# A change to a kernel

A Trainium2 kernel in Tile. Each change is traced through the code before it is run; then its result is given, and at the end why.

## The inputs

From the reference program:

~~~python
kernel_name = 'mk_gnn_resnorm_d4_gnn_r8_561e7b'
~~~

The reference program's inputs, by name, type and shape:

~~~text
x: float32 [12500, 16]
src: int32 [412500]
dst: int32 [412500]
edge_attr_16: float32 [412500, 16]
edge_type_8: int32 [412500]
L0_gnn_edge_emb: float32 [8, 256]
L0_gnn_w_ih: float32 [48, 16]
L0_gnn_w_hh: float32 [48, 16]
L0_gnn_b_ih: float32 [48]
L0_gnn_b_hh: float32 [48]
L1_gnn_We: float32 [16, 256]
L1_gnn_be: float32 [256]
L1_gnn_bias: float32 [16]
L2_gnn_W1: float32 [8, 16, 16]
L2_gnn_root1: float32 [16, 16]
L2_gnn_b1: float32 [16]
L2_gnn_W2: float32 [8, 16, 16]
L2_gnn_root2: float32 [16, 16]
L2_gnn_b2: float32 [16]
L3_gnn_W1: float32 [64, 32]
L3_gnn_b1: float32 [64]
L3_gnn_W2: float32 [16, 64]
L3_gnn_b2: float32 [16]
~~~

## The kernel

This version passes the check below.

~~~python
from contextlib import ExitStack
import concourse.bass as bass
import concourse.tile as tile
from concourse import mybir
from concourse._compat import with_exitstack
from concourse.masks import make_identity
F32 = mybir.dt.float32
BF16 = mybir.dt.bfloat16
F16 = mybir.dt.float16
I32 = mybir.dt.int32
AF = mybir.ActivationFunctionType
OP = mybir.AluOpType
AX = mybir.AxisListType
PSUM = bass.MemoryType.PSUM
P = 128
D = 16
R = 8
LO = 8
NBLK = 13
NHP = NBLK * P
NPAD = NHP * LO
NH = 1564
NBANK = 4
HB = NH // NBANK
NG = NBLK * LO
CB = NHP // 4
T = 104
G = 8
LN_EPS = 1e-5
@with_exitstack
def gnn_kernel(ctx: ExitStack, tc: tile.TileContext, a: dict, out: bass.AP):
    nc = tc.nc
    nch = a["src"].shape[0] // (P * T)
    n_nodes = out.shape[0]
    const = ctx.enter_context(tc.tile_pool(name="const", bufs=1))
    state = ctx.enter_context(tc.tile_pool(name="state", bufs=1))
    dram = ctx.enter_context(tc.tile_pool(name="dram", bufs=1, space=bass.MemoryType.DRAM))
    ident = const.tile([P, P], F32, name="ident")
    make_identity(nc, ident)
    iota_h = const.tile([P, NH], F16, name="iota_h")
    iota8 = const.tile([P, LO], F32, name="iota8")
    with tc.tile_pool(name="iota", bufs=1) as work:
        iota_i = work.tile([P, NH], I32, name="iota_i")
        nc.gpsimd.iota(iota_i, pattern=[[1, NH]], base=0, channel_multiplier=0)
        nc.vector.tensor_copy(iota_h, iota_i)
        nc.vector.tensor_copy(iota8, iota_i[:, :LO])
    zeros = const.tile([P, 512], BF16, name="zeros")
    nc.vector.memset(zeros, 0.0)
    eps = const.tile([P, 1], F32, name="eps")
    nc.vector.memset(eps, LN_EPS)
    part_i = const.tile([P, 1], I32, name="part_i")
    nc.gpsimd.iota(part_i, pattern=[[0, 1]], base=0, channel_multiplier=1)
    part_lo = const.tile([P, 1], I32, name="part_lo")
    nc.vector.tensor_scalar(part_lo, part_i, 4, None, op0=OP.logical_shift_right)
    part_f = const.tile([P, 1], F32, name="part_f")
    nc.vector.tensor_copy(part_f, part_lo)
    mean_m = const.tile([P, LO, D], F32, name="mean_m")
    nc.vector.tensor_scalar(
        mean_m, iota8[:, :, None].to_broadcast([P, LO, D]), part_f, 1.0 / D, op0=OP.is_equal, op1=OP.mult
    )
    mean_m = mean_m.rearrange("p l f -> p (l f)")
    mid_ctx = ctx.enter_context(ExitStack())
    src = state.tile([P, nch * T], I32, name="src")
    dst = state.tile([P, nch * T], I32, name="dst")
    sum_t = state.tile([P, NHP], F32, name="sum_t")
    dis = state.tile([P, NG], F32, name="dis")
    x3 = state.tile([P, NG, D], F32, name="x3")
    mid = mid_ctx.enter_context(tc.tile_pool(name="mid", bufs=1))
    typ = mid.tile([P, nch * T], I32, name="typ")
    src_typ = mid.tile([P, nch * T], I32, name="src_typ")
    norm = mid.tile([P, nch * T], F32, name="norm")
    for n, (to, name) in enumerate(((src, "src"), (typ, "edge_type_8"), (dst, "dst"))):
        eng = (nc.sync, nc.scalar)[n % 2]
        eng.dma_start(
            to.rearrange("p (c t) -> p c t", t=T), a[name].rearrange("(c p t) -> p c t", p=P, t=T)
        )
    nc.vector.scalar_tensor_tensor(src_typ, src, float(R), typ, op0=OP.mult, op1=OP.add)
    def edges(arr, iv):
        return arr[:, bass.ds(iv * T, T)]
    def diagonal(name, w, cols, pool=const):
        to = pool.tile([P, LO, cols], F32, name=name, bufs=1)
        nc.vector.memset(to, 0.0)
        for l in range(LO):
            (nc.sync, nc.scalar)[l % 2].dma_start(to[l * D : (l + 1) * D, l, :], w)
        return to
    def flat(w):
        return w.rearrange("p l c -> p (l c)")
    def column(name, w, j=0):
        to = const.tile([P, 1], F32, name=name)
        nc.sync.dma_start(to, w[:, j : j + 1])
        return to
    gates_i = [flat(diagonal(f"w_ih{j}", a["w_ih_t"][:, j * D : (j + 1) * D], D)) for j in range(3)]
    gates_h = [flat(diagonal(f"w_hh{j}", a["w_hh_t"][:, j * D : (j + 1) * D], D)) for j in range(3)]
    b_ih = [column(f"b_ih{j}", a["b_ih"], j) for j in range(3)]
    b_hh = [column(f"b_hh{j}", a["b_hh"], j) for j in range(3)]
    b_rz = []
    for j in range(2):
        both = const.tile([P, 1], F32, name=f"b_rz{j}")
        nc.vector.tensor_add(both, b_ih[j], b_hh[j])
        b_rz.append(both)
    l1_bias = column("l1_bias", a["l1_bias"])
    l2_b1 = column("l2_b1", a["l2_b1"])
    l2_b2 = column("l2_b2", a["l2_b2"])
    l3_b1 = column("l3_b1", a["l3_b1"])
    root1 = flat(diagonal("root1", a["l2_root1"], D))
    root2 = flat(diagonal("root2", a["l2_root2"], D))
    with_be = const.tile([P, LO, 2 * D], F32, name="with_be")
    nc.vector.memset(with_be, 0.0)
    nc.vector.tensor_copy(with_be[:, :, :D], ident.rearrange("p (l f) -> p l f", f=D))
    for l in range(LO):
        (nc.sync, nc.scalar)[l % 2].dma_start(with_be[l * D : (l + 1) * D, l, D:], a["l1_be"])
    w1_3 = const.tile([P, 4, P], F32, name="w1_3")
    nc.vector.memset(w1_3, 0.0)
    for j in range(4):
        for s in range(2):
            for v in range(2):
                k = (s ^ v) * D
                (nc.sync, nc.scalar)[v].dma_start(
                    w1_3[32 * j + s * D : 32 * j + (s + 1) * D, j, v * 64 : (v + 1) * 64],
                    a["l3_w1_t"][k : k + D, :],
                )
    w2_3 = const.tile([P, 2 * D], F32, name="w2_3")
    nc.vector.memset(w2_3, 0.0)
    for v in range(2):
        nc.sync.dma_start(w2_3[v * 64 : (v + 1) * 64, v * D : (v + 1) * D], a["l3_w2_t"])
    b2_3 = const.tile([P, D], F32, name="b2_3")
    nc.sync.dma_start(b2_3, a["l3_b2"].to_broadcast([P, D]))
    def rows_of(dst_rows, src_t, psum):
        for b0 in range(0, NBLK, 4):
            n = min(4, NBLK - b0)
            tp = psum.tile([P, 4, P], F32, name="tp", bufs=2)
            for b in range(n):
                nc.tensor.transpose(tp[:, b, :], src_t[:, (b0 + b) * P : (b0 + b + 1) * P], ident)
            nc.scalar.copy(dst_rows[:, b0 * P : (b0 + n) * P], tp[:, :n, :].rearrange("p b f -> p (b f)"))
    def layer_norm_t(y, s, work, psum):
        for c in range(0, NHP, CB):
            cols = slice(c, c + CB)
            mean = psum.tile([P, CB], F32, name="ln_mean")
            nc.tensor.matmul(mean, mean_m, s[:, cols], start=True, stop=True)
            d = work.tile([P, CB], F32, name="ln_d")
            nc.vector.tensor_sub(d, s[:, cols], mean)
            sq = work.tile([P, CB], F32, name="ln_sq")
            nc.vector.tensor_mul(sq, d, d)
            var = psum.tile([P, CB], F32, name="ln_var")
            nc.tensor.matmul(var, mean_m, sq, start=True, stop=True)
            sd = work.tile([P, CB], F32, name="ln_sd")
            nc.scalar.activation(sd, var, AF.Sqrt, bias=eps)
            inv = work.tile([P, CB], F32, name="ln_inv")
            nc.vector.reciprocal(inv, sd)
            nc.vector.tensor_mul(y[:, cols], d, inv)
    def bc(v):
        return v[:, :, None].to_broadcast([P, NG, D])
    def layer_norm_rows(y, s, work):
        m = work.tile([P, NG], F32, name="lr_m")
        nc.vector.tensor_reduce(m, s, AX.X, OP.add)
        nc.vector.tensor_scalar(m, m, 1.0 / D, None, op0=OP.mult)
        d = work.tile([P, NG, D], F32, name="lr_d")
        nc.vector.tensor_sub(d, s, bc(m))
        sq = work.tile([P, NG, D], F32, name="lr_sq")
        nc.vector.tensor_mul(sq, d, d)
        v = work.tile([P, NG], F32, name="lr_v")
        nc.vector.tensor_reduce(v, sq, AX.X, OP.add)
        sd = work.tile([P, NG], F32, name="lr_sd")
        nc.scalar.activation(sd, v, AF.Sqrt, bias=eps, scale=1.0 / D)
        inv = work.tile([P, NG], F32, name="lr_inv")
        nc.vector.reciprocal(inv, sd)
        nc.vector.tensor_mul(y, d, bc(inv))
    def by_type_table(name, x_t, w, work, psum):
        tab = dram.tile([NPAD * R, D], F32, name=name)
        view = tab.rearrange("(b p r) m -> b p (r m)", p=P, r=LO * R)
        half = LO // 2 * R * D
        for b in range(NBLK):
            row = work.tile([P, 2, half], F32, name="tab_row", bufs=3)
            for h in range(2):
                ps = psum.tile([P, half], F32, name="tab_ps", bufs=2)
                nc.tensor.matmul(
                    ps, x_t[:, b * P : (b + 1) * P], flat(w)[:, h * half : (h + 1) * half], start=True, stop=True
                )
                nc.scalar.copy(row[:, h, :], ps)
            nc.sync.dma_start(view[b], row.rearrange("p h c -> p (h c)"))
        return tab
    def open_sum(psum, name="acc"):
        acc = psum.tile([P, NBANK, 512], F32, name=name, bufs=1)
        for b in range(NBANK):
            nc.tensor.matmul(acc[:, b, :HB], zeros[:, :P], zeros[:, :HB], start=True, stop=False, skip_group_check=True)
        return acc
    def close_sum(acc, to):
        for b in range(NBANK):
            nc.tensor.matmul(acc[:, b, :HB], zeros[:, :P], zeros[:, :HB], start=False, stop=True, skip_group_check=True)
        nc.vector.memset(to[:, NH:], 0.0)
        for b in range(NBANK):
            if b % 2:
                nc.scalar.copy(to[:, b * HB : (b + 1) * HB], acc[:, b, :HB])
            else:
                nc.vector.tensor_copy(to[:, b * HB : (b + 1) * HB], acc[:, b, :HB])
    def split(idx, hi, lo, work):
        hi_i = work.tile([P, T], I32, name="hi_i")
        nc.vector.tensor_scalar(hi_i, idx, 3, None, op0=OP.logical_shift_right)
        nc.vector.tensor_copy(hi, hi_i)
        lo_i = work.tile([P, T], I32, name="lo_i")
        nc.vector.tensor_scalar(lo_i, idx, LO - 1, None, op0=OP.bitwise_and)
        nc.vector.tensor_copy(lo, lo_i)
    def gather(to, tab, idx, t):
        nc.gpsimd.indirect_dma_start(
            out=to, out_offset=None, in_=tab, in_offset=bass.IndirectOffsetOnAxis(ap=idx[:, t : t + 1], axis=0)
        )
    def one_hot(work, name, value, n, bufs=3):
        oh = work.tile([P, n], BF16, name=name, bufs=bufs)
        nc.vector.tensor_scalar(oh, iota_h[:, :n], value, None, op0=OP.is_equal)
        return oh
    def add_messages(acc, msg, hi, lo, work):
        lo_oh = work.tile([P, G, LO], BF16, name="lo_oh")
        nc.vector.tensor_tensor(
            lo_oh,
            lo[:, :, None].to_broadcast([P, G, LO]),
            iota8[:, None, :].to_broadcast([P, G, LO]),
            op=OP.is_equal,
        )
        p0 = work.tile([P, G, D], BF16, name="part0")
        nc.scalar.copy(p0, msg)
        r1 = work.tile([P, G, D], F32, name="rest1")
        nc.vector.tensor_sub(r1, msg, p0)
        p1 = work.tile([P, G, D], BF16, name="part1")
        nc.scalar.copy(p1, r1)
        p2 = work.tile([P, G, D], BF16, name="part2")
        nc.vector.tensor_sub(p2, r1, p1)
        placed = []
        for k, part in enumerate((p0, p1, p2)):
            st = work.tile([P, G, LO, D], BF16, name=f"placed{k}")
            nc.vector.tensor_tensor(
                st,
                lo_oh[:, :, :, None].to_broadcast([P, G, LO, D]),
                part[:, :, None, :].to_broadcast([P, G, LO, D]),
                op=OP.mult,
            )
            placed.append(st)
        for t in range(G):
            hi_oh = one_hot(work, "hi_oh", hi[:, t : t + 1], NH, bufs=4)
            for st in placed:
                for b in range(NBANK):
                    nc.tensor.matmul(
                        acc[:, b, :HB],
                        st[:, t].rearrange("p l f -> p (l f)"),
                        hi_oh[:, b * HB : (b + 1) * HB],
                        start=False,
                        stop=False,
                        skip_group_check=True,
                    )
    def over_chunks(stages, name):
        with tc.tile_pool(name=name + "_pipe", bufs=1) as pipe_pool:
            tc.For_i_pipelined(stages, 0, nch, pool=pipe_pool, unroll=2, name=name)
    x0_t = mid.tile([P, NHP], F32, name="x0_t")
    x1_t = mid.tile([P, NHP], F32, name="x1_t")
    x2_t = mid.tile([P, NHP], F32, name="x2_t")
    with tc.tile_pool(name="n0", bufs=2) as work, tc.tile_pool(name="n0p", bufs=2, space=PSUM) as psum:
        x_rows = work.tile([P, NBLK, LO * D], F32, name="x_rows", bufs=1)
        nc.sync.dma_start(x_rows, a["x"].rearrange("(b p l) m -> p b (l m)", p=P, l=LO))
        rows_of(x0_t, x_rows.rearrange("p b f -> p (b f)"), psum)
        w_0 = diagonal("w_0", a["l0_emb_t"], R * D, work)
        tab0 = by_type_table("tab0", x0_t, w_0, work, psum)
    with tc.tile_pool(name="e0", bufs=2) as work, tc.tile_pool(name="e0p", bufs=1, space=PSUM) as psum:
        acc = open_sum(psum)
        NC2 = NG * R // 2
        cnt_ps = psum.tile([P, 2, 512], F32, name="cnt_ps", bufs=1)
        deg_ps = psum.tile([P, 512], F32, name="deg_ps", bufs=1)
        for to in (cnt_ps[:, 0, :NC2], cnt_ps[:, 1, :NC2], deg_ps[:, :NG]):
            nc.tensor.matmul(to, zeros[:, :P], zeros[:, : to.shape[1]], start=True, stop=False, skip_group_check=True)
        def fetch0(pipe, iv):
            msg = pipe.intermediate_tile([P, T, D], F32, name="msg0")
            key = pipe.intermediate_tile([P, T], I32, name="key0")
            hi = pipe.intermediate_tile([P, T], F32, name="hi0")
            lo = pipe.intermediate_tile([P, T], F32, name="lo0")
            at = [pipe.intermediate_tile([P, T], F32, name=f"at{k}") for k in range(4)]
            nc.gpsimd.tensor_copy(key, edges(src_typ, iv))
            for t in range(T):
                gather(msg[:, t, :], tab0, key, t)
            split(edges(dst, iv), hi, lo, work)
            for idx, row, col, by_type in ((dst, at[0], at[1], True), (src, at[2], at[3], False)):
                p_i = work.tile([P, T], I32, name="p_i")
                nc.vector.tensor_scalar(
                    p_i, edges(idx, iv), 3, P - 1, op0=OP.logical_shift_right, op1=OP.bitwise_and
                )
                nc.vector.tensor_copy(row, p_i)
                b_i = work.tile([P, T], I32, name="b_i")
                nc.vector.tensor_scalar(b_i, edges(idx, iv), 10, None, op0=OP.logical_shift_right)
                l_i = work.tile([P, T], I32, name="l_i")
                nc.vector.tensor_scalar(l_i, edges(idx, iv), LO - 1, None, op0=OP.bitwise_and)
                node = work.tile([P, T], F32, name="node") if by_type else col
                nc.vector.scalar_tensor_tensor(node, b_i, float(LO), l_i, op0=OP.mult, op1=OP.add)
                if by_type:
                    nc.vector.scalar_tensor_tensor(col, node, float(R), edges(typ, iv), op0=OP.mult, op1=OP.add)
            return (msg, hi, lo, *at)
        def sum0(pipe, iv, got):
            msg, hi, lo, row_d, col_d, row_s, col_s = got
            for g in range(0, T, G):
                s = slice(g, g + G)
                add_messages(acc, msg[:, s, :], hi[:, s], lo[:, s], work)
                for t in range(g, g + G):
                    c = slice(t, t + 1)
                    in_row = one_hot(work, "in_row", row_d[:, c], P)
                    in_col = one_hot(work, "in_col", col_d[:, c], NG * R)
                    for h in range(2):
                        nc.tensor.matmul(
                            cnt_ps[:, h, :NC2], in_row, in_col[:, h * NC2 : (h + 1) * NC2],
                            start=False, stop=False, skip_group_check=True,
                        )
                    out_row = one_hot(work, "out_row", row_s[:, c], P)
                    out_col = one_hot(work, "out_col", col_s[:, c], NG)
                    nc.tensor.matmul(deg_ps[:, :NG], out_row, out_col, start=False, stop=False, skip_group_check=True)
        over_chunks([fetch0, sum0], "layer0")
        close_sum(acc, sum_t)
        for to in (cnt_ps[:, 0, :NC2], cnt_ps[:, 1, :NC2], deg_ps[:, :NG]):
            nc.tensor.matmul(to, zeros[:, :P], zeros[:, : to.shape[1]], start=False, stop=True, skip_group_check=True)
        cnt = work.tile([P, NG, R], F32, name="cnt", bufs=1)
        cnt_f = cnt.rearrange("p n r -> p (n r)")
        for h in range(2):
            nc.vector.tensor_copy(cnt_f[:, h * NC2 : (h + 1) * NC2], cnt_ps[:, h, :NC2])
        deg = work.tile([P, NG], F32, name="deg")
        nc.vector.tensor_reduce(deg, cnt, AX.X, OP.add)
        nc.vector.tensor_add(deg, deg, deg_ps[:, :NG])
        nc.vector.tensor_scalar(deg, deg, 1e-5, None, op0=OP.max)
        root = work.tile([P, NG], F32, name="root")
        nc.scalar.activation(root, deg, AF.Sqrt)
        nc.vector.reciprocal(dis, root)
        nc.vector.tensor_scalar(cnt, cnt, 1.0, None, op0=OP.max)
        inv_cnt = work.tile([P, NG * R], F32, name="inv_cnt")
        nc.vector.reciprocal(inv_cnt, cnt_f)
        tab_n = dram.tile([NPAD * R, 1], F32, name="tab_n")
        nc.sync.dma_start(
            tab_n.rearrange("(b p r) o -> p b (r o)", p=P, r=LO * R), inv_cnt.rearrange("p (b r) -> p b r", b=NBLK)
        )
    with tc.tile_pool(name="n1", bufs=2) as work, tc.tile_pool(name="n1p", bufs=1, space=PSUM) as psum:
        pre_t = work.tile([P, NHP], F32, name="pre_t", bufs=1)
        for c in range(0, NHP, CB):
            cols = slice(c, c + CB)
            m, x = sum_t[:, cols], x0_t[:, cols]
            gate = []
            for j in range(2):
                ps = psum.tile([P, CB], F32, name=f"gate_ps{j}")
                nc.tensor.matmul(ps, gates_i[j], m, start=True, stop=False)
                nc.tensor.matmul(ps, gates_h[j], x, start=False, stop=True)
                g = work.tile([P, CB], F32, name=f"gate{j}")
                nc.scalar.activation(g, ps, AF.Sigmoid, bias=b_rz[j])
                gate.append(g)
            i_n = psum.tile([P, CB], F32, name="i_n")
            nc.tensor.matmul(i_n, gates_i[2], m, start=True, stop=True)
            h_n = psum.tile([P, CB], F32, name="h_n")
            nc.tensor.matmul(h_n, gates_h[2], x, start=True, stop=True)
            rh = work.tile([P, CB], F32, name="rh")
            nc.vector.scalar_tensor_tensor(rh, h_n, b_hh[2], gate[0], op0=OP.add, op1=OP.mult)
            nc.vector.tensor_add(rh, rh, i_n)
            n = work.tile([P, CB], F32, name="n")
            nc.scalar.activation(n, rh, AF.Tanh, bias=b_ih[2])
            d = work.tile([P, CB], F32, name="d")
            nc.vector.tensor_sub(d, x, n)
            nc.vector.tensor_mul(d, d, gate[1])
            nc.vector.tensor_add(d, d, n)
            nc.vector.tensor_add(pre_t[:, cols], d, x)
        layer_norm_t(x1_t, pre_t, work, psum)
        tab1 = dram.tile([NPAD, 2 * D], F32, name="tab1")
        view1 = tab1.rearrange("(b p l) m -> b p (l m)", p=P, l=LO)
        dst_typ = typ
        nc.vector.scalar_tensor_tensor(dst_typ, dst, float(R), typ, op0=OP.mult, op1=OP.add)
        for b in range(NBLK):
            ps = psum.tile([P, LO * 2 * D], F32, name="tab1_ps", bufs=2)
            nc.tensor.matmul(ps, x1_t[:, b * P : (b + 1) * P], flat(with_be), start=True, stop=True)
            row = work.tile([P, LO * 2 * D], F32, name="tab1_row")
            nc.scalar.copy(row, ps)
            nc.sync.dma_start(view1[b], row)
    ea = a["edge_attr_16"].rearrange("(c p t) k -> c p (t k)", p=P, t=T)
    with tc.tile_pool(name="e1", bufs=2) as work, tc.tile_pool(name="e1p", bufs=1, space=PSUM) as psum:
        w_e = diagonal("w_e", a["l1_we"], D * D, work)
        acc = open_sum(psum)
        def fetch1(pipe, iv):
            row = pipe.intermediate_tile([P, T, 2 * D], F32, name="row1")
            at = pipe.intermediate_tile([P, T * D], F32, name="attr")
            idx = pipe.intermediate_tile([P, T], I32, name="idx1")
            key = pipe.intermediate_tile([P, T], I32, name="key1")
            w = pipe.intermediate_tile([P, T], F32, name="norm1")
            hi = pipe.intermediate_tile([P, T], F32, name="hi1")
            lo = pipe.intermediate_tile([P, T], F32, name="lo1")
            nc.sync.dma_start(at, ea[bass.ds(iv, 1)].rearrange("o p m -> p (o m)"))
            nc.gpsimd.tensor_copy(idx, edges(src, iv))
            nc.gpsimd.tensor_copy(key, edges(dst_typ, iv))
            for t in range(T):
                gather(row[:, t, :], tab1, idx, t)
            for t in range(T):
                gather(w[:, t : t + 1], tab_n, key, t)
            split(edges(dst, iv), hi, lo, work)
            return row, at, w, hi, lo
        def sum1(pipe, iv, got):
            row, at, w, hi, lo = got
            nc.vector.tensor_copy(edges(norm, iv), w)
            for g in range(0, T, G):
                s = slice(g, g + G)
                tp = psum.tile([P, P], F32, name="attr_ps", bufs=1)
                nc.tensor.transpose(tp, at[:, g * D : (g + G) * D], ident)
                at_t = work.tile([P, P], F32, name="attr_t")
                nc.scalar.copy(at_t, tp)
                prod = work.tile([P, G, D, D], F32, name="prod")
                for j in range(0, G, 2):
                    ps = psum.tile([P, 2, D, D], F32, name="mat_ps", bufs=2)
                    for k in range(2):
                        nc.tensor.matmul(
                            ps[:, k].rearrange("p i o -> p (i o)"), at_t, w_e[:, j + k, :], start=True, stop=True
                        )
                    nc.vector.tensor_tensor(
                        prod[:, j : j + 2],
                        ps,
                        row[:, g + j : g + j + 2, :D, None].to_broadcast([P, 2, D, D]),
                        op=OP.mult,
                    )
                msg = work.tile([P, G, D], F32, name="msg1")
                nc.vector.tensor_reduce(msg, prod.rearrange("p g i o -> p g o i"), AX.X, OP.add)
                nc.vector.tensor_add(msg, msg, row[:, s, D:])
                add_messages(acc, msg, hi[:, s], lo[:, s], work)
        over_chunks([fetch1, sum1], "layer1")
        close_sum(acc, sum_t)
    with tc.tile_pool(name="n2", bufs=2) as work, tc.tile_pool(name="n2p", bufs=2, space=PSUM) as psum:
        pre_t = work.tile([P, NHP], F32, name="pre_t", bufs=1)
        nc.vector.scalar_tensor_tensor(pre_t, x1_t, l1_bias, x1_t, op0=OP.add, op1=OP.add)
        nc.vector.tensor_add(pre_t, pre_t, sum_t)
        layer_norm_t(x2_t, pre_t, work, psum)
        w_2a = diagonal("w_2a", a["l2_w1"], R * D, work)
        tab2a = by_type_table("tab2a", x2_t, w_2a, work, psum)
    def relational(tab, name):
        with tc.tile_pool(name=name, bufs=2) as work, tc.tile_pool(name=name + "p", bufs=1, space=PSUM) as psum:
            acc = open_sum(psum)
            def fetch2(pipe, iv):
                got = pipe.intermediate_tile([P, T, D], F32, name="row2")
                key = pipe.intermediate_tile([P, T], I32, name="key2")
                w = pipe.intermediate_tile([P, T], F32, name="norm2")
                hi = pipe.intermediate_tile([P, T], F32, name="hi2")
                lo = pipe.intermediate_tile([P, T], F32, name="lo2")
                nc.gpsimd.tensor_copy(key, edges(src_typ, iv))
                for t in range(T):
                    gather(got[:, t, :], tab, key, t)
                nc.vector.tensor_copy(w, edges(norm, iv))
                split(edges(dst, iv), hi, lo, work)
                return got, w, hi, lo
            def sum2(pipe, iv, tiles):
                got, w, hi, lo = tiles
                for g in range(0, T, G):
                    s = slice(g, g + G)
                    msg = work.tile([P, G, D], F32, name="msg2")
                    nc.vector.tensor_tensor(
                        msg, got[:, s, :], w[:, s, None].to_broadcast([P, G, D]), op=OP.mult
                    )
                    add_messages(acc, msg, hi[:, s], lo[:, s], work)
            over_chunks([fetch2, sum2], name)
            close_sum(acc, sum_t)
    def with_root(to, x_t, root, bias, func, psum):
        for c in range(0, NHP, CB):
            cols = slice(c, c + CB)
            ps = psum.tile([P, CB], F32, name="root_ps", bufs=2)
            nc.tensor.matmul(ps, root, x_t[:, cols], start=True, stop=True)
            nc.vector.tensor_add(to[:, cols], sum_t[:, cols], ps)
            nc.scalar.activation(to[:, cols], to[:, cols], func, bias=bias)
    relational(tab2a, "layer2a")
    h_t = x0_t
    with tc.tile_pool(name="n3", bufs=2) as work, tc.tile_pool(name="n3p", bufs=2, space=PSUM) as psum:
        with_root(h_t, x2_t, root1, l2_b1, AF.Relu, psum)
        w_2b = diagonal("w_2b", a["l2_w2"], R * D, work)
        tab2b = by_type_table("tab2b", h_t, w_2b, work, psum)
    relational(tab2b, "layer2b")
    with tc.tile_pool(name="n4", bufs=1) as work, tc.tile_pool(name="n4p", bufs=2, space=PSUM) as psum:
        o_t = x1_t
        with_root(o_t, h_t, root2, l2_b2, AF.Identity, psum)
        o = work.tile([P, NG, D], F32, name="o")
        rows_of(o.rearrange("p n f -> p (n f)"), o_t, psum)
        x2 = work.tile([P, NG, D], F32, name="x2")
        rows_of(x2.rearrange("p n f -> p (n f)"), x2_t, psum)
        top = work.tile([P, NG], F32, name="top")
        nc.vector.tensor_reduce(top, o, AX.X, OP.max)
        nc.vector.tensor_sub(o, o, bc(top))
        e = work.tile([P, NG, D], F32, name="e")
        nc.scalar.activation(e, o, AF.Exp)
        tot = work.tile([P, NG], F32, name="tot")
        nc.vector.tensor_reduce(tot, e, AX.X, OP.add)
        log = work.tile([P, NG], F32, name="log")
        nc.scalar.activation(log, tot, AF.Ln)
        nc.vector.tensor_sub(o, o, bc(log))
        nc.vector.tensor_add(o, o, x2)
        layer_norm_rows(x3, o, work)
        both = work.tile([P, NG, 2, D], F32, name="both")
        nc.scalar.copy(both[:, :, 0, :], x3)
        nc.vector.tensor_mul(both[:, :, 1, :], x3, bc(dis))
        tab3 = dram.tile([NPAD, 2 * D], F32, name="tab3")
        nc.sync.dma_start(
            tab3.rearrange("(b p l) m -> p b (l m)", p=P, l=LO), both.rearrange("p (b l) s f -> p b (l s f)", l=LO)
        )
    mid_ctx.close()
    with tc.tile_pool(name="e3", bufs=2) as work, tc.tile_pool(name="e3p", bufs=1, space=PSUM) as psum:
        acc = open_sum(psum)
        def fetch3(pipe, iv):
            row = pipe.intermediate_tile([P, T, 2, 2, D], F32, name="row3")
            idx = [pipe.intermediate_tile([P, T], I32, name=f"idx3{k}") for k in range(2)]
            hi = pipe.intermediate_tile([P, T, 2], F32, name="hi3")
            lo = pipe.intermediate_tile([P, T, 2], F32, name="lo3")
            for k, arr in enumerate((src, dst)):
                nc.gpsimd.tensor_copy(idx[k], edges(arr, iv))
            for t in range(T):
                for k in range(2):
                    gather(row[:, t, k].rearrange("p s f -> p (s f)"), tab3, idx[k], t)
            for k in range(2):
                split(idx[k], hi[:, :, k], lo[:, :, k], work)
            return row, hi, lo
        def reflect(to, v, x):
            full = [P, 2 * G, D]
            p = work.tile(full, F32, name="refl_p")
            nc.vector.tensor_mul(p, v, x)
            dot = work.tile([P, 2 * G], F32, name="refl_dot")
            nc.vector.tensor_reduce(dot, p, AX.X, OP.add)
            q = work.tile(full, F32, name="refl_q")
            nc.vector.tensor_mul(q, v, dot[:, :, None].to_broadcast(full))
            nc.vector.scalar_tensor_tensor(to, q, -2.0, x, op0=OP.mult, op1=OP.add)
        def sum3(pipe, iv, got):
            row, hi, lo = got
            full = [P, 2 * G, D]
            for g in range(0, T, G):
                s = slice(g, g + G)
                v = work.tile(full, F32, name="v")
                for q in range(0, G, 4):
                    x = work.tile([P, 4, 2, D], F32, name="x_q")
                    nc.scalar.copy(x, row[:, g + q : g + q + 4, :, 0, :])
                    tp = psum.tile([P, P], F32, name="x_ps", bufs=1)
                    nc.tensor.transpose(tp, x.rearrange("p t k f -> p (t k f)"), ident)
                    x_t = work.tile([P, P], F32, name="x_t")
                    nc.scalar.copy(x_t, tp)
                    hid_ps = psum.tile([P, 4, P], F32, name="hid_ps", bufs=2)
                    for j in range(4):
                        nc.tensor.matmul(hid_ps[:, j, :], w1_3[:, j, :], x_t, start=True, stop=True)
                    hid = work.tile([P, 4, P], F32, name="hid")
                    nc.scalar.activation(hid, hid_ps, AF.Relu, bias=l3_b1)
                    v_ps = psum.tile([P, 8, D], F32, name="v_ps", bufs=1)
                    for j in range(4):
                        nc.tensor.matmul(
                            v_ps[:, 2 * j : 2 * j + 2, :].rearrange("p k f -> p (k f)"), hid[:, j, :], w2_3,
                            start=True, stop=True,
                        )
                    nc.vector.tensor_tensor(
                        v[:, 2 * q : 2 * q + 8, :], v_ps, b2_3[:, None, :].to_broadcast([P, 8, D]), op=OP.add
                    )
                sq = work.tile(full, F32, name="sq")
                nc.vector.tensor_mul(sq, v, v)
                n2 = work.tile([P, 2 * G], F32, name="n2")
                nc.vector.tensor_reduce(n2, sq, AX.X, OP.add)
                nc.vector.tensor_scalar(n2, n2, 1e-24, None, op0=OP.max)
                nrm = work.tile([P, 2 * G], F32, name="nrm")
                nc.scalar.activation(nrm, n2, AF.Sqrt)
                inv = work.tile([P, 2 * G], F32, name="inv")
                nc.vector.reciprocal(inv, nrm)
                nc.vector.tensor_mul(v, v, inv[:, :, None].to_broadcast(full))
                xs = work.tile(full, F32, name="xs")
                nc.scalar.copy(xs, row[:, s, :, 1, :].rearrange("p t k f -> p (t k) f"))
                once = work.tile(full, F32, name="once")
                reflect(once, v, xs)
                swapped = work.tile([P, G, 2, D], F32, name="swapped")
                pairs = once.rearrange("p (t k) f -> p t k f", k=2)
                for k in range(2):
                    nc.scalar.copy(swapped[:, :, k, :], pairs[:, :, 1 - k, :])
                msg = work.tile(full, F32, name="msg3")
                reflect(msg, v, swapped.rearrange("p t k f -> p (t k) f"))
                hi_g = hi[:, s, :].rearrange("p t k -> p (t k)")
                lo_g = lo[:, s, :].rearrange("p t k -> p (t k)")
                for h in range(0, 2 * G, G):
                    add_messages(acc, msg[:, h : h + G, :], hi_g[:, h : h + G], lo_g[:, h : h + G], work)
        over_chunks([fetch3, sum3], "layer3")
        close_sum(acc, sum_t)
    with tc.tile_pool(name="n5", bufs=1) as work, tc.tile_pool(name="n5p", bufs=2, space=PSUM) as psum:
        y = work.tile([P, NG, D], F32, name="y")
        rows_of(y.rearrange("p n f -> p (n f)"), sum_t, psum)
        nc.vector.tensor_mul(y, y, bc(dis))
        nc.vector.tensor_add(y, y, x3)
        nc.vector.tensor_scalar(y, y, 0.0, None, op0=OP.max)
        nc.vector.tensor_add(y, y, x3)
        res = work.tile([P, NG, D], F32, name="res")
        layer_norm_rows(res, y, work)
        rows = res.rearrange("p (b l) f -> p b (l f)", l=LO)
        nb = n_nodes // (P * LO)
        at = nb * P * LO
        nc.sync.dma_start(out[:at].rearrange("(b p l) m -> p b (l m)", p=P, l=LO), rows[:, :nb, :])
        np_ = (n_nodes - at) // LO
        if np_:
            nc.scalar.dma_start(
                out[at : at + np_ * LO].rearrange("(p l) m -> p (l m)", l=LO), rows[:np_, nb, :]
            )
        rest = n_nodes - at - np_ * LO
        if rest:
            nc.sync.dma_start(
                out[at + np_ * LO :].rearrange("(o l) m -> o (l m)", o=1), rows[np_ : np_ + 1, nb, : rest * D]
            )
def _laid_out(i):
    import numpy as np
    n, e = i["x"].shape[0], i["src"].shape[0]
    assert n < NH * LO and n <= NPAD
    e_pad = -e % (P * T)
    def lo_copies(v):
        return np.ascontiguousarray(np.tile(v, (LO,) + (1,) * (v.ndim - 1)))
    z = np.zeros
    return {
        "x": np.concatenate([i["x"], z((NPAD - n, D), i["x"].dtype)]),
        "src": np.concatenate([i["src"], np.full(e_pad, n, i["src"].dtype)]),
        "dst": np.concatenate([i["dst"], np.full(e_pad, n, i["dst"].dtype)]),
        "edge_type_8": np.concatenate([i["edge_type_8"], z(e_pad, i["edge_type_8"].dtype)]),
        "edge_attr_16": np.concatenate([i["edge_attr_16"], z((e_pad, D), i["edge_attr_16"].dtype)]),
        "l0_emb_t": i["L0_gnn_edge_emb"].reshape(R, D, D).transpose(2, 0, 1).reshape(D, R * D),
        "w_ih_t": i["L0_gnn_w_ih"].T,
        "w_hh_t": i["L0_gnn_w_hh"].T,
        "b_ih": lo_copies(i["L0_gnn_b_ih"].reshape(3, D).T),
        "b_hh": lo_copies(i["L0_gnn_b_hh"].reshape(3, D).T),
        "l1_we": i["L1_gnn_We"],
        "l1_be": i["L1_gnn_be"].reshape(D, D),
        "l1_bias": lo_copies(i["L1_gnn_bias"].reshape(D, 1)),
        "l2_w1": i["L2_gnn_W1"].transpose(1, 0, 2).reshape(D, R * D),
        "l2_root1": i["L2_gnn_root1"],
        "l2_b1": lo_copies(i["L2_gnn_b1"].reshape(D, 1)),
        "l2_w2": i["L2_gnn_W2"].transpose(1, 0, 2).reshape(D, R * D),
        "l2_root2": i["L2_gnn_root2"],
        "l2_b2": lo_copies(i["L2_gnn_b2"].reshape(D, 1)),
        "l3_w1_t": i["L3_gnn_W1"].T,
        "l3_b1": np.tile(i["L3_gnn_b1"].reshape(64, 1), (2, 1)),
        "l3_w2_t": i["L3_gnn_W2"].T,
        "l3_b2": i["L3_gnn_b2"].reshape(1, D),
    }
def _program(arrays, n_nodes):
    import concourse.bacc as bacc
    nc = bacc.Bacc("TRN2", target_bir_lowering=False, num_devices=1)
    aps = {
        name: nc.dram_tensor(f"in_{name}", v.shape, mybir.dt.from_np(v.dtype), kind="ExternalInput").ap()
        for name, v in arrays.items()
    }
    out = nc.dram_tensor("out", (n_nodes, D), F32, kind="ExternalOutput").ap()
    with tile.TileContext(nc) as tc:
        gnn_kernel(tc, aps, out)
    return nc
def kernel(**inputs):
    import numpy as np
    from concourse.bass_utils import run_bass_kernel_spmd
    i = {k: np.asarray(v) for k, v in inputs.items()}
    arrays = {k: np.ascontiguousarray(v) for k, v in _laid_out(i).items()}
    nc = _program(arrays, i["x"].shape[0])
    r = run_bass_kernel_spmd(nc, [{f"in_{k}": v for k, v in arrays.items()}], core_ids=[0])
    return r.results[0]["out"]
~~~

## The check

Each version is built for the chip and then run in the instruction-level simulator with its race detector on. The run must end, and the outputs must be finite and agree with the reference within bounds. A version can fail by a data race, a semaphore race, a deadlock, NaN or inf, wrong values, a read of memory that it has not written, or a refusal by the build. The simulator fills memory that was never written with NaN and refuses most reads of bytes that still belong to an earlier tile. Tile gives a tile its slot at its first write; tiles of one tag take their slots in the order in which the code first writes them, while other ready work may be reordered; a deadlock over slots is found when the kernel is built. The race detector takes semaphore waits and drains, with what follows from them, as order. Queue order serves between TensorE's matmuls and transposes, except in the row-tile case below; on another engine it does not order a compute instruction's write after an earlier compute instruction's read, whatever the distance. It also counts as data races, when nothing orders them, two engines on one PSUM bank and 32-partition quadrant, reads included; two matmuls from different row tiles of one tiling mode into one bank and quadrant; and two Pool instructions in which different Q7 cores both read or both write the same 16 partitions, the cores being counted from each operand's start partition. A wait on an engine's compute instruction covers its earlier compute instructions. Most reads of SBUF or PSUM bytes last written under another tensor's name are refused, padding included.

## Change 1, to the kernel above

~~~diff
--- before.py
+++ after.py
@@ -208,7 +208,7 @@
         oh = work.tile([P, n], BF16, name=name, bufs=bufs)
         nc.vector.tensor_scalar(oh, iota_h[:, :n], value, None, op0=OP.is_equal)
         return oh
-    def add_messages(acc, msg, hi, lo, work):
+    def place(msg, lo, work, bufs=2):
         lo_oh = work.tile([P, G, LO], BF16, name="lo_oh")
         nc.vector.tensor_tensor(
             lo_oh,
@@ -216,38 +216,57 @@
             iota8[:, None, :].to_broadcast([P, G, LO]),
             op=OP.is_equal,
         )
+        placed = []
+        def at_lo(part):
+            st = work.tile([P, G, LO, D], BF16, name=f"placed{len(placed)}", bufs=bufs)
+            nc.vector.tensor_tensor(
+                st,
+                lo_oh[:, :, :, None].to_broadcast([P, G, LO, D]),
+                part[:, :, None, :].to_broadcast([P, G, LO, D]),
+                op=OP.mult,
+            )
+            placed.append(st.rearrange("p g l f -> p g (l f)"))
         p0 = work.tile([P, G, D], BF16, name="part0")
         nc.scalar.copy(p0, msg)
         r1 = work.tile([P, G, D], F32, name="rest1")
         nc.vector.tensor_sub(r1, msg, p0)
         p1 = work.tile([P, G, D], BF16, name="part1")
         nc.scalar.copy(p1, r1)
+        at_lo(p0)
+        yield
         p2 = work.tile([P, G, D], BF16, name="part2")
         nc.vector.tensor_sub(p2, r1, p1)
-        placed = []
-        for k, part in enumerate((p0, p1, p2)):
-            st = work.tile([P, G, LO, D], BF16, name=f"placed{k}")
-            nc.vector.tensor_tensor(
-                st,
-                lo_oh[:, :, :, None].to_broadcast([P, G, LO, D]),
-                part[:, :, None, :].to_broadcast([P, G, LO, D]),
-                op=OP.mult,
-            )
-            placed.append(st)
-        for t in range(G):
-            hi_oh = one_hot(work, "hi_oh", hi[:, t : t + 1], NH, bufs=4)
-            for st in placed:
-                for b in range(NBANK):
-                    nc.tensor.matmul(
-                        acc[:, b, :HB],
-                        st[:, t].rearrange("p l f -> p (l f)"),
-                        hi_oh[:, b * HB : (b + 1) * HB],
-                        start=False,
-                        stop=False,
-                        skip_group_check=True,
-                    )
+        at_lo(p1)
+        at_lo(p2)
+        return placed
+    def add_message(acc, placed, t, hi, work):
+        hi_oh = one_hot(work, "hi_oh", hi, NH, bufs=4)
+        for st in placed:
+            for b in range(NBANK):
+                nc.tensor.matmul(
+                    acc[:, b, :HB], st[:, t, :], hi_oh[:, b * HB : (b + 1) * HB],
+                    start=False, stop=False, skip_group_check=True,
+                )
+    def over_groups(prepare, add):
+        def rest(steps):
+            while True:
+                try:
+                    next(steps)
+                except StopIteration as e:
+                    return e.value
+        ready = rest(prepare(0))
+        for g in range(T // G):
+            steps = prepare(g + 1) if g + 1 < T // G else iter(())
+            found = None
+            for t, it in ready:
+                add(g * G, t, it)
+                try:
+                    next(steps)
+                except StopIteration as e:
+                    found = e.value if e.value is not None else found
+            ready = found if found is not None else rest(steps)
     def over_chunks(stages, name):
-        with tc.tile_pool(name=name + "_pipe", bufs=1) as pipe_pool:
+        with tc.tile_pool(name=name + "_pipe", bufs=1) as pipe_pool, tc.manual_schedule():
             tc.For_i_pipelined(stages, 0, nch, pool=pipe_pool, unroll=2, name=name)
     x0_t = mid.tile([P, NHP], F32, name="x0_t")
     x1_t = mid.tile([P, NHP], F32, name="x1_t")
@@ -292,21 +311,24 @@
             return (msg, hi, lo, *at)
         def sum0(pipe, iv, got):
             msg, hi, lo, row_d, col_d, row_s, col_s = got
-            for g in range(0, T, G):
-                s = slice(g, g + G)
-                add_messages(acc, msg[:, s, :], hi[:, s], lo[:, s], work)
-                for t in range(g, g + G):
-                    c = slice(t, t + 1)
-                    in_row = one_hot(work, "in_row", row_d[:, c], P)
-                    in_col = one_hot(work, "in_col", col_d[:, c], NG * R)
-                    for h in range(2):
-                        nc.tensor.matmul(
-                            cnt_ps[:, h, :NC2], in_row, in_col[:, h * NC2 : (h + 1) * NC2],
-                            start=False, stop=False, skip_group_check=True,
-                        )
-                    out_row = one_hot(work, "out_row", row_s[:, c], P)
-                    out_col = one_hot(work, "out_col", col_s[:, c], NG)
-                    nc.tensor.matmul(deg_ps[:, :NG], out_row, out_col, start=False, stop=False, skip_group_check=True)
+            def prepare(g):
+                s = slice(g * G, (g + 1) * G)
+                placed = yield from place(msg[:, s, :], lo[:, s], work)
+                return [(t, placed) for t in range(G)]
+            def add(g0, t, placed):
+                c = slice(g0 + t, g0 + t + 1)
+                add_message(acc, placed, t, hi[:, c], work)
+                in_row = one_hot(work, "in_row", row_d[:, c], P)
+                in_col = one_hot(work, "in_col", col_d[:, c], NG * R)
+                for h in range(2):
+                    nc.tensor.matmul(
+                        cnt_ps[:, h, :NC2], in_row, in_col[:, h * NC2 : (h + 1) * NC2],
+                        start=False, stop=False, skip_group_check=True,
+                    )
+                out_row = one_hot(work, "out_row", row_s[:, c], P)
+                out_col = one_hot(work, "out_col", col_s[:, c], NG)
+                nc.tensor.matmul(deg_ps[:, :NG], out_row, out_col, start=False, stop=False, skip_group_check=True)
+            over_groups(prepare, add)
         over_chunks([fetch0, sum0], "layer0")
         close_sum(acc, sum_t)
         for to in (cnt_ps[:, 0, :NC2], cnt_ps[:, 1, :NC2], deg_ps[:, :NG]):
@@ -391,29 +413,41 @@
         def sum1(pipe, iv, got):
             row, at, w, hi, lo = got
             nc.vector.tensor_copy(edges(norm, iv), w)
-            for g in range(0, T, G):
-                s = slice(g, g + G)
+            def prepare(g):
+                s = slice(g * G, (g + 1) * G)
                 tp = psum.tile([P, P], F32, name="attr_ps", bufs=1)
-                nc.tensor.transpose(tp, at[:, g * D : (g + G) * D], ident)
+                nc.tensor.transpose(tp, at[:, g * G * D : (g + 1) * G * D], ident)
                 at_t = work.tile([P, P], F32, name="attr_t")
                 nc.scalar.copy(at_t, tp)
+                yield
                 prod = work.tile([P, G, D, D], F32, name="prod")
-                for j in range(0, G, 2):
+                def matrices(j):
                     ps = psum.tile([P, 2, D, D], F32, name="mat_ps", bufs=2)
                     for k in range(2):
                         nc.tensor.matmul(
                             ps[:, k].rearrange("p i o -> p (i o)"), at_t, w_e[:, j + k, :], start=True, stop=True
                         )
+                    return ps
+                ps = matrices(0)
+                for j in range(0, G, 2):
+                    yield
+                    after = matrices(j + 2) if j + 2 < G else None
                     nc.vector.tensor_tensor(
                         prod[:, j : j + 2],
                         ps,
-                        row[:, g + j : g + j + 2, :D, None].to_broadcast([P, 2, D, D]),
+                        row[:, g * G + j : g * G + j + 2, :D, None].to_broadcast([P, 2, D, D]),
                         op=OP.mult,
                     )
+                    ps = after
                 msg = work.tile([P, G, D], F32, name="msg1")
                 nc.vector.tensor_reduce(msg, prod.rearrange("p g i o -> p g o i"), AX.X, OP.add)
                 nc.vector.tensor_add(msg, msg, row[:, s, D:])
-                add_messages(acc, msg, hi[:, s], lo[:, s], work)
+                yield
+                placed = yield from place(msg, lo[:, s], work)
+                return [(t, placed) for t in range(G)]
+            def add(g0, t, placed):
+                add_message(acc, placed, t, hi[:, g0 + t : g0 + t + 1], work)
+            over_groups(prepare, add)
         over_chunks([fetch1, sum1], "layer1")
         close_sum(acc, sum_t)
     with tc.tile_pool(name="n2", bufs=2) as work, tc.tile_pool(name="n2p", bufs=2, space=PSUM) as psum:
@@ -440,13 +474,16 @@
                 return got, w, hi, lo
             def sum2(pipe, iv, tiles):
                 got, w, hi, lo = tiles
-                for g in range(0, T, G):
-                    s = slice(g, g + G)
+                def prepare(g):
+                    s = slice(g * G, (g + 1) * G)
                     msg = work.tile([P, G, D], F32, name="msg2")
-                    nc.vector.tensor_tensor(
-                        msg, got[:, s, :], w[:, s, None].to_broadcast([P, G, D]), op=OP.mult
-                    )
-                    add_messages(acc, msg, hi[:, s], lo[:, s], work)
+                    nc.vector.tensor_tensor(msg, got[:, s, :], w[:, s, None].to_broadcast([P, G, D]), op=OP.mult)
+                    yield
+                    placed = yield from place(msg, lo[:, s], work)
+                    return [(t, placed) for t in range(G)]
+                def add(g0, t, placed):
+                    add_message(acc, placed, t, hi[:, g0 + t : g0 + t + 1], work)
+                over_groups(prepare, add)
             over_chunks([fetch2, sum2], name)
             close_sum(acc, sum_t)
     def with_root(to, x_t, root, bias, func, psum):
@@ -513,34 +550,60 @@
             nc.vector.tensor_reduce(dot, p, AX.X, OP.add)
             q = work.tile(full, F32, name="refl_q")
             nc.vector.tensor_mul(q, v, dot[:, :, None].to_broadcast(full))
-            nc.vector.scalar_tensor_tensor(to, q, -2.0, x, op0=OP.mult, op1=OP.add)
+            for k in range(2):
+                nc.vector.scalar_tensor_tensor(to(k), q[:, k::2, :], -2.0, x[:, k::2, :], op0=OP.mult, op1=OP.add)
         def sum3(pipe, iv, got):
             row, hi, lo = got
             full = [P, 2 * G, D]
-            for g in range(0, T, G):
-                s = slice(g, g + G)
+            ends = row.rearrange("p t k s f -> p (t k) s f")
+            hi_e = hi.rearrange("p t k -> p (t k)")
+            lo_e = lo.rearrange("p t k -> p (t k)")
+            def prepare(g):
+                e0 = 2 * g * G
                 v = work.tile(full, F32, name="v")
-                for q in range(0, G, 4):
-                    x = work.tile([P, 4, 2, D], F32, name="x_q")
-                    nc.scalar.copy(x, row[:, g + q : g + q + 4, :, 0, :])
+                x = work.tile(full, F32, name="x")
+                nc.scalar.copy(x, ends[:, e0 : e0 + 2 * G, 0, :])
+                yield
+                def turned(q):
                     tp = psum.tile([P, P], F32, name="x_ps", bufs=1)
-                    nc.tensor.transpose(tp, x.rearrange("p t k f -> p (t k f)"), ident)
+                    nc.tensor.transpose(tp, x[:, 8 * q : 8 * q + 8, :].rearrange("p e f -> p (e f)"), ident)
                     x_t = work.tile([P, P], F32, name="x_t")
                     nc.scalar.copy(x_t, tp)
-                    hid_ps = psum.tile([P, 4, P], F32, name="hid_ps", bufs=2)
+                    return x_t
+                def hidden(x_t):
+                    ps = psum.tile([P, 4, P], F32, name="hid_ps", bufs=2)
                     for j in range(4):
-                        nc.tensor.matmul(hid_ps[:, j, :], w1_3[:, j, :], x_t, start=True, stop=True)
+                        nc.tensor.matmul(ps[:, j, :], w1_3[:, j, :], x_t, start=True, stop=True)
                     hid = work.tile([P, 4, P], F32, name="hid")
-                    nc.scalar.activation(hid, hid_ps, AF.Relu, bias=l3_b1)
-                    v_ps = psum.tile([P, 8, D], F32, name="v_ps", bufs=1)
+                    nc.scalar.activation(hid, ps, AF.Relu, bias=l3_b1)
+                    return hid
+                def normals(hid):
+                    ps = psum.tile([P, 8, D], F32, name="v_ps", bufs=1)
                     for j in range(4):
                         nc.tensor.matmul(
-                            v_ps[:, 2 * j : 2 * j + 2, :].rearrange("p k f -> p (k f)"), hid[:, j, :], w2_3,
+                            ps[:, 2 * j : 2 * j + 2, :].rearrange("p k f -> p (k f)"), hid[:, j, :], w2_3,
                             start=True, stop=True,
                         )
+                    return ps
+                def biased(q, ps):
                     nc.vector.tensor_tensor(
-                        v[:, 2 * q : 2 * q + 8, :], v_ps, b2_3[:, None, :].to_broadcast([P, 8, D]), op=OP.add
+                        v[:, 8 * q : 8 * q + 8, :], ps, b2_3[:, None, :].to_broadcast([P, 8, D]), op=OP.add
                     )
+                x_0 = turned(0)
+                yield
+                hid_0 = hidden(x_0)
+                x_1 = turned(1)
+                yield
+                hid_1 = hidden(x_1)
+                yield
+                v_0 = normals(hid_0)
+                yield
+                yield
+                biased(0, v_0)
+                v_1 = normals(hid_1)
+                yield
+                yield
+                biased(1, v_1)
                 sq = work.tile(full, F32, name="sq")
                 nc.vector.tensor_mul(sq, v, v)
                 n2 = work.tile([P, 2 * G], F32, name="n2")
@@ -548,23 +611,27 @@
                 nc.vector.tensor_scalar(n2, n2, 1e-24, None, op0=OP.max)
                 nrm = work.tile([P, 2 * G], F32, name="nrm")
                 nc.scalar.activation(nrm, n2, AF.Sqrt)
+                yield
                 inv = work.tile([P, 2 * G], F32, name="inv")
                 nc.vector.reciprocal(inv, nrm)
                 nc.vector.tensor_mul(v, v, inv[:, :, None].to_broadcast(full))
-                xs = work.tile(full, F32, name="xs")
-                nc.scalar.copy(xs, row[:, s, :, 1, :].rearrange("p t k f -> p (t k) f"))
+                yield
                 once = work.tile(full, F32, name="once")
-                reflect(once, v, xs)
-                swapped = work.tile([P, G, 2, D], F32, name="swapped")
-                pairs = once.rearrange("p (t k) f -> p t k f", k=2)
-                for k in range(2):
-                    nc.scalar.copy(swapped[:, :, k, :], pairs[:, :, 1 - k, :])
+                reflect(lambda k: once[:, 1 - k :: 2, :], v, ends[:, e0 : e0 + 2 * G, 1, :])
+                yield
                 msg = work.tile(full, F32, name="msg3")
-                reflect(msg, v, swapped.rearrange("p t k f -> p (t k) f"))
-                hi_g = hi[:, s, :].rearrange("p t k -> p (t k)")
-                lo_g = lo[:, s, :].rearrange("p t k -> p (t k)")
+                reflect(lambda k: msg[:, k::2, :], v, once)
+                yield
+                tiles = []
                 for h in range(0, 2 * G, G):
-                    add_messages(acc, msg[:, h : h + G, :], hi_g[:, h : h + G], lo_g[:, h : h + G], work)
+                    placed = yield from place(msg[:, h : h + G, :], lo_e[:, e0 + h : e0 + h + G], work, bufs=4)
+                    tiles += [(h + t, (placed, t)) for t in range(G)]
+                    yield
+                return tiles
+            def add(g0, e, it):
+                placed, t = it
+                add_message(acc, placed, t, hi_e[:, 2 * g0 + e : 2 * g0 + e + 1], work)
+            over_groups(prepare, add)
         over_chunks([fetch3, sum3], "layer3")
         close_sum(acc, sum_t)
     with tc.tile_pool(name="n5", bufs=1) as work, tc.tile_pool(name="n5p", bufs=2, space=PSUM) as psum:
~~~

### Trace

1. Hunks in order.
 - `add_messages` splits into a generator `place` (tags `lo_oh`, `part0..2`, `rest1`, `placed0..2`, with `bufs` for placed) and `add_message` (tag `hi_oh`, 4 `acc` banks).
 - `over_groups` is new: it drains `prepare(0)`, then advances `prepare(g+1)` once per `add` of group g.
 - `over_chunks` gains `tc.manual_schedule()`.
 - `sum0` moves to prepare/add, with `cnt_ps` and `deg_ps` in `add`.
 - `sum1` moves likewise, with `mat_ps` filled one pair ahead and `attr_ps`, `prod`, `msg1`.
 - `sum2` moves likewise.
 - `reflect` writes through `to(k)` in two strided halves.
 - `sum3` gets views `ends`, `hi_e`, `lo_e`; tile `x` replaces `x_q`; `xs` and `swapped` go; placed gets `bufs=4`.

2. Does `over_groups` lose a generator's value? T // G is 13.
 - Layer 0: `place` has one yield. In group 0 the first `next` yields and the second raises StopIteration with the list, so `found` is set. Later `next` calls raise with value None, and `found = e.value if e.value is not None else found` keeps the list.
 - Layer 2: two yields, same result.
 - Layer 1: one yield after `at_t`, four in the j loop, one after `msg`, one in `place`, so seven. The eighth of eight calls returns the list.
 - Layer 3: after `x` 1, `x_0` 2, `x_1` 3, `hid_1` 4, then 5 and 6, then 7 and 8, `nrm` 9, `inv` 10, `once` 11, `msg` 12, then two per half, 13 to 16. Sixteen adds consume exactly sixteen yields; `found` is None, and `rest(steps)` takes the StopIteration value.
 - Last trip g=12: `iter(())` gives None, `ready` becomes None, and the loop is over. No group is lost or doubled.

3. Do the slots of `placed` run out when instructions stay in program order? Layers 0 to 2, bufs=2: group 0 holds slot 0, and group 1's writes take slot 1 during group 0's adds. Group 2's tiles are written during group 1's adds, after the last group 0 matmul in the code, so slot 0's release rests only on earlier instructions. In the middle, group 7 is placed during group 6 in the slot of group 5, which is finished. The last group prepares nothing, and the next chunk's `prepare(0)` finds both earlier users behind it.
 Layer 3 has two placements per group: groups g and g+1 need four live tiles per tag, and `bufs=4` is passed. With 2 this would have cycled; `work, bufs=4)` closes it.

4. Other tags in lookahead.
 - `lo_oh`, `part*` and `rest1` are used only inside one `place`, and the two halves in layer 3 run one after the other.
 - `mat_ps`, bufs=2: `matrices(0)` takes A, `matrices(2)` takes B, the multiply reads A, `matrices(4)` takes A after that read, and the multiply reads B. At j=6 `after` is None. Each reuse waits on an earlier read.
 - `attr_ps`, bufs=1: copied to `at_t` before the next transpose. `at_t` has two slots; one is live at a time.
 - `hid_ps`: two slots, each read by its Relu at once. `hid`: two slots, and `hid_0` is used by `normals(hid_0)` after `hid_1` is written, so exactly two are live.
 - `x_ps`, bufs=1: `turned(1)` waits on the copy in `turned(0)`, which comes earlier in ScalarE order.
 - `v_ps`, bufs=1: `biased(0, v_0)` stands before `v_1 = normals(hid_1)`.
 - `v`: its first write is `biased(0, ...)`, two slots, one live per group.
 No slot waits on a later line.

5. Can engine order form a cycle across `add` and `prepare`? In a middle add t=4, VectorE writes `hi_oh` into the slot of t=0, whose twelve matmuls precede it on TensorE and need only placed tiles already built. The next VectorE operation of `prepare` waits at most on work issued earlier. On ScalarE in layer 3 the order is copy x, copy x_t0, Relu 0, copy x_t1, Relu 1; on TensorE it is transpose 0, hidden 0, transpose 1, hidden 1. Every wait points backwards, so there is no cycle.

6. PSUM. Layer 1 uses 4 + 1 + 2 = 7 banks, since one `mat_ps` tile is 512 fp32, a full bank. Layer 3 uses 4 + 1 + 2 + 1 = 8. Layer 0 keeps 4 + 2 + 1 = 7. The lookahead matmuls write a different bank from the one VectorE reads. The Trainium skill's PSUM page makes two engines on one bank and quadrant an error; two live `mat_ps` tiles lie in separate banks, and Tile supplies the waits on reuse.
 Does interleaving transposes or start=True matmuls clear the bits of open `acc`? That page confines a `first_mm` clear to the bank it writes, and those tiles are not in `acc`'s banks. The accumulating matmuls keep `start=False`.

7. Does the swapped reflection keep its meaning? Before, `once` was the reflection and `swapped[k] = once[1-k]`. Now for k=0, `q[:, 0::2]` and `x[:, 0::2]` go to `once[:, 1::2]`; for k=1 odd rows go to even rows. Each selects 8 of 16 rows, so shapes are [P, 8, 16] throughout. `once` thus holds the swapped result, fully written by the two halves. The second call uses `msg[:, k::2, :]` from even rows to even rows, and the dot product reads all of `once` with the same `v`. The arithmetic matches. The output is not its own input, so no overlap arises.

8. Indices in layer 3. `row` is [P, 104, 2, 2, 16]: t steps 64 elements and k steps 32, so `(t k)` merges into 208 rows of step 32. For g=0, e0=0; for g=6, e0=96, covering t 48 to 55; for g=12, e0=192, covering 192..207. `x` slices 8q:8q+8 equal the earlier four edges by two ends. `biased` writes v rows 0..7 and 8..15. `add` reads `hi_e` at 2*g0+e with g0=96, e=15: 207, the last. `lo_e` has the same base as msg half h. In layer 1 the transposed columns for g=12 are 1536:1664, the width T*D. All agree.

9. Split arithmetic in `place`. `at_lo(p0)` runs before the yield; p2 is then made from `r1` and `p1`, both still held. The tags come from `len(placed)` as 0, 1, 2. The view `(l f)` keeps step 1, and `st[:, t, :]` is 128 columns, as before.

10. SBUF in layer 3. Placed grows by 3 × 2 × 2048 = 12288 bytes; `x` adds 1024 over `x_q`; `xs` and `swapped` free 4096. Net +9216. Work tags then come to about 62 KB, constants about 15 KB, state about 14 KB plus 832 bytes per chunk, and one set of pipe tiles is 29120 bytes. With two or three sets this is about 149 to 178 KB plus the chunk term, against about 208 KiB. How many sets of pipe tiles the pipeline keeps is not printed, so the total cannot be formed exactly. `mid` is closed by then, which leaves this layer room.

11. `tc.manual_schedule()` is a builder call whose body is not printed. The traces above hold in code order, and the pipeline's own tiles are written and read as before. Strided slices and `scalar_tensor_tensor` on them are SBUF operands from partition 0, legal on VectorE.

12. Weighing: control flow, slot counts, banks, swapping and indices all close. The riskiest new access is the next group's placed tiles in layer 3 while two older ones are in use, closed by `bufs=4`. Residual risks are SBUF space in layer 3 and the unprinted scheduling call. The forecast is a pass.

Verdict before the run: it passes the check (chance of passing: 82 in 100).

### Result

The version passed the check.

## Why change 1 passed

A near version deadlocked:

~~~text
DeadlockException: Deadlock detected!
Tile placed0_31687 (needed by I-31688, InstTensorTensor from kernel.py::222) is waiting for a slot of tag 'placed0' (without tag= or offset=, a tile's tag is its name) of pool 'e3' (bufs=2); all of that tag's slots are held by placed0_31380, placed0_31643.
If the tiles on a line above must be live at the same time, raise bufs= for their tag or give some of them another tag.
  line 709, in kernel: nc = _program(arrays, i["x"].shape[0])
  line 701, in _program: with tile.TileContext(nc) as tc:
~~~

From that version to this one:

~~~diff
--- before.py
+++ after.py
@@ -209,5 +209,5 @@
         nc.vector.tensor_scalar(oh, iota_h[:, :n], value, None, op0=OP.is_equal)
         return oh
-    def place(msg, lo, work):
+    def place(msg, lo, work, bufs=2):
         lo_oh = work.tile([P, G, LO], BF16, name="lo_oh")
         nc.vector.tensor_tensor(
@@ -219,5 +219,5 @@
         placed = []
         def at_lo(part):
-            st = work.tile([P, G, LO, D], BF16, name=f"placed{len(placed)}")
+            st = work.tile([P, G, LO, D], BF16, name=f"placed{len(placed)}", bufs=bufs)
             nc.vector.tensor_tensor(
                 st,
@@ -625,5 +625,5 @@
                 tiles = []
                 for h in range(0, 2 * G, G):
-                    placed = yield from place(msg[:, h : h + G, :], lo_e[:, e0 + h : e0 + h + G], work)
+                    placed = yield from place(msg[:, h : h + G, :], lo_e[:, e0 + h : e0 + h + G], work, bufs=4)
                     tiles += [(h + t, (placed, t)) for t in range(G)]
                     yield
~~~

The easiest place to break was layer 3's lookahead over the `placed` tags. With no room for reordering assumed, `over_groups` emits one step of `prepare` after each `add`, and `sum3` has sixteen steps for sixteen adds. Step thirteen writes the next group's first `placed0`, when the old first half (adds 0 to 7) is finished. Step fifteen writes the second `placed0`, after the fifteenth add. The old second half is still needed by the sixteenth add, and the next group's first half is unread. So three `placed0` tiles must coexist.

The near version left them at the pool's two slots. Its message names tag `placed0`, pool `e3`, `bufs=2`, and two holders, `placed0_31380` and `placed0_31643`; likely these are the old second half and the new first half. The write I-31688 waited for a matmul that the code issues after it. The deciding rule comes from that message: a tile waits while all slots of its tag are held.

The lines that differ are `def place(msg, lo, work, bufs=2)`, `bufs=bufs` on the tile, and `bufs=4` in `sum3`. Four covers three. Layers 0 to 2 keep two slots, and at most two of their groups are live.

On a chip. No chip run of this version is shown, and a pass in the simulator leaves that open.

The trace in hindsight. The forecast was right, and step 3 decided it, naming `bufs=4` and the cycle with two slots.

Step 3 is false in "need four live tiles per tag": `placed0` needs three, since the old first half is done after the eighth add. `placed1` and `placed2` of the second half are written after the sixteenth add and need two.

Step 10 is false in "constants about 15 KB": the named constant tiles other than single columns sum to 12568 bytes, and the sixteen one-element columns add little, about 13 KB.

Steps 10 and 11 rested on what is not printed: how many sets of pipe tiles the pipeline keeps, and the body of `tc.manual_schedule()`. The pass settles those doubts for this build and its inputs.

To carry over. When a software pipeline interleaves the next group's preparation with the current group's use in a fixed order, find for each tag the step that writes it and count the tiles still needed by later lines. Compare that count with the tag's `bufs`.
